# A change to a kernel

A Trainium2 kernel in raw Bass. Each change is traced through the code before it is run; then its result is given, and at the end why.

## The inputs

The reference program's inputs, by name, type and shape:

~~~text
L0_attn_x: float32 [2, 1024, 256]
L0_attn_Wqk: float32 [256, 256]
L0_attn_bqk: float32 [256]
L0_attn_Wv: float32 [256, 256]
L0_attn_bv: float32 [256]
L0_attn_Wu: float32 [256, 256]
L0_attn_bu: float32 [256]
L0_attn_Wo: float32 [256, 256]
L0_attn_bo: float32 [256]
L0_attn_ln_g: float32 [256]
L0_attn_ln_b: float32 [256]
L0_ffn_gate_w: float32 [8, 256]
L0_ffn_w1: float32 [8, 512, 256]
L0_ffn_w2: float32 [8, 256, 512]
L0_ffn_w3: float32 [8, 512, 256]
~~~

## The kernel

This version passes the check below. Parts that the changes do not touch are left out, as marked.

~~~python
import math
from contextlib import ExitStack
import concourse.bass as bass
from concourse import mybir
F32 = mybir.dt.float32
F16 = mybir.dt.float16
I32 = mybir.dt.int32
ALU = mybir.AluOpType
ACT = mybir.ActivationFunctionType
AX = mybir.AxisListType
P = 128
D = 256
KD = D // P
TOKENS = 2048
BATCHES = 2
TT = TOKENS // P
TB = TT // BATCHES
NP = TT // 2
HD = 16
E = 8
I = 512
IC = I // P
TOPK = 2
ST = TOPK * TOKENS // P + E - 1
PADS = ST - TOPK * TOKENS // P
WCOLS = 2 * KD * I + IC * D
W1, W3, W2 = 0, KD * I, 2 * KD * I
ROW = D + 2
AC = E + 4 * D
GATE, WU, WQ, WO = 0, E, E + D, E + 3 * D
SCALE = 64.0
K_SCALE = SCALE
V_SCALE = 2.0 * SCALE
KV_SCALE = 1.0 / K_SCALE
EPS = 1e-5
BIG = 1e30
CH = 4
XM = CH + (TT - CH) // 2
DVE_TURNED = (5, 9, 13)
DVE_LO = 13
POOL_COLS = W2 * 3 // 4
NEWTON = 3
ROUTE_WORDS = 3 * TT * E + 2 * TOPK * TT * E + 6 * TT + TOPK * TT + E * TT + 5 * E + E * E \
    + ST * (E - 1) + ST + PADS * E + PADS
RSQRT_OPS = 2 + 3 * NEWTON
def build(nc, x, wattn, wexp, params, bias_rows, out):
    ctx = ExitStack()
    with ctx:
        def sb(name, shape, dt=F32):
            return ctx.enter_context(nc.sbuf_tensor(name, shape, dt))
        def psum(name):
            return ctx.enter_context(nc.psum_tensor(name, [P, 512], F32))
        def sem(name):
            return ctx.enter_context(nc.semaphore(name))
        def view(base, start, shape, dt=F32):
            n = 1
            for s in shape:
                n *= s
            words = n if dt != F16 else n // 2
            v = base[:, start:start + words]
            if dt != F32:
                v = v.bitcast(dt)
            if len(shape) == 2:
                v = v.rearrange("p (a b) -> p a b", b=shape[1])
            if len(shape) == 3:
                v = v.rearrange("p (a b c) -> p a b c", b=shape[1], c=shape[2])
            return v
        regions = sb("regions", [P, (E + 2) * WCOLS])
        w16 = regions[:, 0:E * WCOLS].bitcast(F16).rearrange("p (e h c) -> p e h c", e=E, h=2)
        attn32 = view(regions, 9 * WCOLS, [KD * AC])
        wa16 = sb("wa16", [P, 2, KD * AC], F16)
        area = sb("area", [P, TT * D])
        xrow = sb("xrow", [P, TT, ROW])
        xT = sb("xT", [P, TT, 2 * KD, P], F16)
        uT = xT[:, :, :, :].rearrange("p t c i -> p (t c i)").bitcast(F32)
        kT = sb("kT", [P, TT, 2 * KD, P], F16)
        xn32 = kT[:, :, :, :].rearrange("p t c i -> p (t c i)").bitcast(F32).rearrange("p (t d) -> p t d", d=D)
        padrow = sb("padrow", [P, ROW])
        qv_bias = sb("qv_bias", [2, 2 * D])
        qv_bias32 = sb("qv_bias32", [2, 2 * D])
        qv_bias16 = sb("qv_bias16", [2, 2 * D], F16)
        row_no = sb("row_no", [2, 1])
        o_bias = sb("o_bias", [P, D])
        par = sb("par", [P, 3, KD])
        ident = sb("ident", [P, P], F16)
        strict = sb("strict", [P, P], F16)
        ones = sb("ones", [P, P], F16)
        kv_mask = sb("kv_mask", [P, P])
        rev = sb("rev", [P, E])
        before = sb("before", [P, E, E])
# ... lines 91 to 101 left out
        padslot = sb("padslot", [P, PADS], I32)
# ... lines 103 to 106 left out
        newton = sb("newton", [P, 2, TT])
        shift = sb("shift", [P, TT])
        kv32 = [view(area, 512 * r, [2 * D]) for r in range(CH)]
        krow = view(area, 2048, [CH, 2 * D], F16)
        n32 = view(area, 512, [2, D])
        n16 = view(area, 1024, [2, 2 * D], F16)
        yT = view(area, 1536, [KD, 2 * P])
        z32 = view(area, 2048, [KD * 2 * P])
        z16 = view(area, 2560, [2, KD * 2 * P], F16)
        fin = view(area, 3072, [2, D])
        stats2 = view(area, 3584, [2, 6])
        mv2 = view(area, 3600, [2, 2])
        rstd2 = view(area, 3608, [2])
        stage = regions[:, E * WCOLS:(E + 2) * WCOLS]
        xg = [view(stage, 256 * r, [2 * KD, P], F16) for r in range(4)]
        meta = [view(stage, 1024 + 4 * r, [2]) for r in range(4)]
        s32 = [view(stage, 1040 + 512 * r, [I]) for r in range(2)]
        h32 = [view(stage, 2064 + 512 * r, [I]) for r in range(2)]
        h16 = [view(stage, 3088 + 512 * r, [2, I], F16) for r in range(2)]
        ysb = [view(stage, 4112 + 256 * r, [D]) for r in range(2)]
        hT = [view(stage, 4624 + 512 * r, [2 * IC, P], F16) for r in range(2)]
        bank = [psum(f"bank{i}") for i in range(8)]
        ps_gate, ps_route, ps_total = bank[0], bank[1], bank[4]
        ps_qv, ps_kv = bank[2:4] + bank[6:8], bank[4:6]
        ps_x, ps_u = ps_qv, bank[0:2]
        ps_a, ps_b = bank[0:2], bank[2:4]
        ps_y = bank[4:6]
        ps_c0, ps_c1 = bank[6], bank[7]
        slots = nc.dram_tensor("slots", [ST * P, ROW], F32, kind="Internal").ap()
        x_first = sem("x_first")
        x_mid = sem("x_mid")
        x_last = sem("x_last")
        attn_loaded = sem("attn_loaded")
        bias_loaded = sem("bias_loaded")
        raw_loaded = [sem(f"raw_loaded{e}") for e in range(E)]
        pool_const = sem("pool_const")
        consts_ready = sem("consts_ready")
        log_scale_set = sem("log_scale_set")
        qv_bias_loaded = sem("qv_bias_loaded")
# ... lines 146 to 171 left out
        mask_ready = sem("mask_ready")
        totals_done = sem("totals_done")
        ranks_done = sem("ranks_done")
        gate_ready = sem("gate_ready")
        slot_ready = sem("slot_ready")
        scattered1 = [sem(f"scattered1_{g}") for g in range(TT // CH)]
        pads_scattered = sem("pads_scattered")
        gate2_placed = sem("gate2_placed")
        scattered2 = sem("scattered2")
        base_written = sem("base_written")
        qv_done = sem("qv_done")
        exps_ready = sem("exps_ready")
        kv32_ready = sem("kv32_ready")
        kh_ready = sem("kh_ready")
        kl_ready = sem("kl_ready")
        kT_done = sem("kT_done")
        kv_mm = sem("kv_mm")
        kvm_ready = sem("kvm_ready")
        kv_hi = sem("kv_hi")
# ... lines 191 to 193 left out
        hT_done = [sem(f"hT_done{r}") for r in range(2)]
        a_done = sem("a_done")
        b_done = sem("b_done")
        s_ready = sem("s_ready")
        h_ready = sem("h_ready")
        hh_ready = sem("hh_ready")
        hl_ready = sem("hl_ready")
        y_done = sem("y_done")
        y_ready = sem("y_ready")
        y_added = sem("y_added")
        u_done = sem("u_done")
        uT_ready = sem("uT_ready")
        gates_ready = sem("gates_ready")
        o_done = sem("o_done")
        c_stats = sem("c_stats")
        c_mv = sem("c_mv")
        c_rstd = sem("c_rstd")
        n_ready = sem("n_ready")
        nh_ready = sem("nh_ready")
        nl_ready = sem("nl_ready")
        nT_done = sem("nT_done")
        yT_ready = sem("yT_ready")
        z_ready = sem("z_ready")
        zh_ready = sem("zh_ready")
        zl_ready = sem("zl_ready")
        f_done = sem("f_done")
        fin_ready = sem("fin_ready")
        fin_added = sem("fin_added")
        held = sem("held")
        def wait(eng, semaphore, value):
            if not (isinstance(value, int) and value <= 0):
                eng.wait_ge(semaphore, value)
        def is_first(s):
            return isinstance(s, int) and s == 0
        def hold(eng, semaphore, value):
            eng.wait_ge(semaphore, value)
            eng.sem_inc(held, 1)
        x_tiles = x.rearrange("(t p) d -> p t d", p=P)
        out_pairs = out[0:TOKENS, :].rearrange("(i j p) d -> p i j d", j=2, p=P)
        slot_tiles = slots.rearrange("(s p) c -> p s c", p=P)
        slots16 = slots.bitcast(F16).rearrange("(s p) c -> s p c", p=P)
        xrow16 = xrow[:, :, 0:D].bitcast(F16)
        STEPS = [(2, NP // BATCHES + 1, 0), (NP // BATCHES + 1, NP + 1, 1)]
        TAIL = range(4 * (NP + 1), ST)
        block = ctx.enter_context(nc.Block())
        @block.sync
        def _(sp):
            sp.dma_start(view(area, 0, [CH, D]), x_tiles[:, 0:CH, :]).then_inc(x_first, 16)
            sp.dma_start(qv_bias[:], bias_rows[0:2 * D].partition_broadcast(2)).then_inc(qv_bias_loaded, 16)
            sp.dma_start(view(area, CH * D, [XM - CH, D]), x_tiles[:, CH:XM, :]).then_inc(x_mid, 16)
            sp.dma_start(view(area, XM * D, [TT - XM, D]), x_tiles[:, XM:TT, :]).then_inc(x_last, 16)
            sp.dma_start(attn32, wattn).then_inc(attn_loaded, 16)
            sp.dma_start(par[:], params).then_inc(bias_loaded, 16)
            sp.dma_start(o_bias[:], bias_rows[2 * D:3 * D].partition_broadcast(P)).then_inc(bias_loaded, 16)
            def load_expert(e):
                sp.dma_start(regions[:, (e + 2) * WCOLS:(e + 3) * WCOLS], wexp[e]).then_inc(raw_loaded[e], 16)
            for e in range(E - 1):
                load_expert(e)
            sp.wait_ge(attn_lo, 1 + KD)
            load_expert(E - 1)
            def transpose_k(g):
                sp.wait_ge(kl_ready, CH * (g + 1))
                sp.dma_start_transpose(kT[:, CH * g:CH * (g + 1), :, :].rearrange("p t c i -> p (t c) i"),
                                       krow[:, :, :].rearrange("p t d -> p (t d)")).then_inc(kT_done, 16)
            transpose_k(0)
            transpose_k(1)
            sp.dma_start(out[0:TOKENS, :], x).then_inc(base_written, 16)
            sp.wait_ge(consts_ready, 1)
            sp.dma_start(out[TOKENS:TOKENS + P, :], padrow[:, 0:D]).then_inc(base_written, 16)
            transpose_k(2)
            for g in range(TT // CH):
                sp.wait_ge(scattered1[g], 16 * CH)
            sp.wait_ge(pads_scattered, 16 * PADS)
            sp.wait_ge(scattered2, 16 * TT)
            sp.wait_ge(w_lo, E - 2)
            def load_x(t, r, first=False):
                if not first:
                    hold(sp, b_done, t - 3)
                sp.dma_start_transpose(
                    xg[r], slots16[bass.ds(t, 1), :, 0:2 * D].rearrange("a p c -> (a p) c")
                ).then_inc(xg_loaded[r], 16)
            def slot_step(t, r, first=False, more=True):
                r2 = r % 2
                hold(sp, hl_ready, t + 1)
                if not (first and r < 2):
                    hold(sp, y_done, t - 1)
                sp.dma_start_transpose(hT[r2], h16[r2][:, :, :].rearrange("p h i -> p (h i)")
                                       ).then_inc(hT_done[r2], 16)
                if more:
                    load_x(t + 3, (r + 3) % 4, first and r == 0)
                if not first:
                    hold(sp, y_added, 16 * (t - 3))
                sp.dma_start(meta[r], slot_tiles[:, bass.ds(t, 1), D:ROW].rearrange("p a c -> p (a c)")
                             ).then_inc(meta_loaded[r], 16)
            for r in range(3):
                load_x(r, r, True)
            transpose_k(3)
            for r in range(4):
                slot_step(r, r, first=True)
            with sp.Fori(1, NP + 1) as s:
                for r in range(4):
                    slot_step(4 * s + r, r)
            for t in TAIL:
                slot_step(t, t % 4, more=t + 3 < ST)
            sp.wait_ge(y_added, 16 * ST)
            sp.wait_ge(fin_added, 16 * NP)
        @block.gpsimd
        def _(pool):
            g = nc.gpsimd
            g.memset(ident[:], 0.0).then_inc(pool_const, 1)
            g.memset(strict[:], 1.0).then_inc(pool_const, 1)
            g.memset(kv_mask[:], KV_SCALE / (K_SCALE * V_SCALE)).then_inc(pool_const, 1)
            g.memset(before[:], 1.0).then_inc(pool_const, 1)
            g.memset(padrow[:], 0.0).then_inc(pool_const, 1)
            g.memset(ones[:], 1.0).then_inc(pool_const, 1)
            g.iota(rev[:], pattern=[[-1, E]], base=E, channel_multiplier=0,
                   allow_small_or_imprecise_dtypes=True).then_inc(pool_const, 1)
            g.iota(step128[:], pattern=[[P, TT]], base=0, channel_multiplier=0,
                   allow_small_or_imprecise_dtypes=True).then_inc(pool_const, 1)
            g.iota(tile_no[:], pattern=[[1, ST]], base=0, channel_multiplier=0,
                   allow_small_or_imprecise_dtypes=True).then_inc(pool_const, 1)
            g.iota(pad_no[:], pattern=[[P, PADS]], base=0, channel_multiplier=1,
                   allow_small_or_imprecise_dtypes=True).then_inc(pool_const, 1)
            g.iota(xrow[:, :, D:D + 1].bitcast(I32), pattern=[[P, TT], [0, 1]], base=0,
                   channel_multiplier=1).then_inc(pool_const, 1)
            g.iota(row_no[:], pattern=[[0, 1]], base=0, channel_multiplier=1,
                   allow_small_or_imprecise_dtypes=True).then_inc(pool_const, 1)
            pool.wait_ge(pool_const, 12)
            g.affine_select(out=ident[:], in_=ident[:], compare_op=ALU.not_equal, fill=1.0, base=0,
                            pattern=[[-1, P]], channel_multiplier=1).then_inc(pool_const, 1)
            g.affine_select(out=strict[:], in_=strict[:], compare_op=ALU.is_gt, fill=0.0, base=0,
                            pattern=[[1, P]], channel_multiplier=-1).then_inc(pool_const, 1)
            g.affine_select(out=before[:], in_=before[:], compare_op=ALU.is_gt, fill=0.0, base=0,
                            pattern=[[1, E], [-1, E]], channel_multiplier=0).then_inc(pool_const, 1)
            blocks = kv_mask[:, :].rearrange("p (g d) -> p g d", d=HD)
            g.affine_select(out=blocks, in_=blocks, compare_op=ALU.is_ge, fill=0.0, base=0,
                            pattern=[[-HD, P // HD], [0, HD]], channel_multiplier=1).then_inc(pool_const, 1)
            g.iota(padrow[:, D:D + 1].bitcast(I32), pattern=[[0, 1]], base=TOKENS,
                   channel_multiplier=1).then_inc(pool_const, 1)
            pool.wait_ge(pool_const, 17)
            g.affine_select(out=blocks, in_=blocks, compare_op=ALU.is_ge, fill=0.0, base=HD - 1,
                            pattern=[[HD, P // HD], [0, HD]], channel_multiplier=-1).then_inc(consts_ready, 1)
            pool.wait_ge(qv_bias_loaded, 16)
            g.tensor_scalar(qv_bias[:, 0:D], qv_bias[:, 0:D], SCALE, SCALE, ALU.mult, ALU.add
                            ).then_inc(bias_scaled, 1)
            g.tensor_scalar(qv_bias[:, D:2 * D], qv_bias[:, D:2 * D], SCALE, None, ALU.mult
                            ).then_inc(bias_scaled, 1)
            for t in range(DVE_LO):
                pool.wait_ge(xh_ready, t + 1)
                g.tensor_tensor(xrow16[:, t, D:2 * D], xn32[:, t, :], xrow16[:, t, 0:D],
                                ALU.subtract).then_inc(xl_ready, 1)
            pool.wait_ge(bias_hi, 1)
            g.tensor_scalar(qv_bias32[:], qv_bias16[:], row_no[:, 0:1], None, ALU.mult).then_inc(bias_lo, 1)
            pool.wait_ge(bias_lo, 1)
            g.tensor_tensor(qv_bias16[:], qv_bias[:], qv_bias32[:], ALU.subtract).then_inc(bias_lo, 1)
            pool.wait_ge(w_scaled, 1)
            g.tensor_tensor(w16[:, 0, 1, 0:POOL_COLS], regions[:, 2 * WCOLS:2 * WCOLS + POOL_COLS],
                            w16[:, 0, 0, 0:POOL_COLS], ALU.subtract).then_inc(w_lo_pool, 1)
            def scatter(index, row):
                return g.indirect_dma_start(slots, bass.IndirectOffsetOnAxis(ap=index, axis=0), row, None)
            pool.wait_ge(slot_ready, 1)
            pool.wait_ge(xl_ready, DVE_LO)
            pool.wait_ge(xl_dve, TT - DVE_LO)
            pool.wait_ge(gate_ready, 2)
            for t in range(TT):
                scatter(slot[:, 0, t:t + 1], xrow[:, t, :]).then_inc(scattered1[t // CH], 16)
            pool.wait_ge(slot_ready, 2)
            for c in range(PADS):
                scatter(padslot[:, c:c + 1], padrow[:]).then_inc(pads_scattered, 16)
            for c in range(TT // CH):
                pool.wait_ge(gate2_placed, c + 1)
                for t in range(CH * c, CH * (c + 1)):
                    scatter(slot[:, 1, t:t + 1], xrow[:, t, :]).then_inc(scattered2, 16)
            def add_expert(t, r, r2):
                hold(pool, y_ready, t + 1)
                g.indirect_dma_start(out, bass.IndirectOffsetOnAxis(ap=meta[r][:, 0:1].bitcast(I32), axis=0),
                                     ysb[r2], None, compute_op=ALU.add).then_inc(y_added, 16)
                pool.wait_ge(y_added, 16 * (t + 1))
            def add_attention(p):
                hold(pool, fin_ready, p + 1)
                g.dma_start(out_pairs[:, bass.ds(p, 1), :, :].rearrange("p a j d -> p (a j) d"), fin,
                            accum_op=ALU.add).then_inc(fin_added, 16)
                pool.wait_ge(fin_added, 16 * (p + 1))
            def step(s):
                add_expert(4 * s, 0, 0)
                add_expert(4 * s + 1, 1, 1)
                if not is_first(s):
                    add_attention(s - 1)
                add_expert(4 * s + 2, 2, 0)
                add_expert(4 * s + 3, 3, 1)
            pool.wait_ge(base_written, 32)
            step(0)
            step(1)
            for lo, hi, b in STEPS:
                with pool.Fori(lo, hi) as s:
                    step(s)
            for t in TAIL:
                add_expert(t, t % 4, t % 2)
        @block.scalar
        def _(act):
            a = nc.scalar
            act.wait_ge(log_scale_set, 1)
            a.activation(warm[:], log_scale[:], ACT.Exp).then_inc(warm_done, 1)
            act.wait_ge(bias_scaled, 2)
            a.activation(qv_bias16[:], qv_bias[:], ACT.Copy).then_inc(bias_hi, 1)
            def x_hi(t):
                act.wait_ge(xn_ready, t + 1)
                a.activation(xrow16[:, t, 0:D], xn32[:, t, :], ACT.Copy).then_inc(xh_ready, 1)
            def xT_out(t):
                act.wait_ge(x_turned, t + 1)
                a.activation(xT[:, t, :, :].rearrange("p c i -> p (c i)"), ps_x[t % CH][:],
                             ACT.Copy).then_inc(xT_act, 1)
            act.wait_ge(shift_ready, 1)
            for t in range(CH):
                a.activation(xn32[:, t, :], view(area, t * D, [D]), ACT.Identity, bias=shift[:, t:t + 1],
                             scale=rstd[:, t:t + 1]).then_inc(xn_ready, 1)
                x_hi(t)
            for t in range(CH):
                xT_out(t)
            act.wait_ge(attn_loaded, 16)
            a.activation(wa16[:, 0, :], attn32, ACT.Copy, scale=SCALE).then_inc(attn_hi, 1)
            x_hi(CH)
            x_hi(CH + 1)
# ... lines 417 to 423 left out
            def raw(e):
                return regions[:, (e + 2) * WCOLS:(e + 3) * WCOLS]
            def hi(e):
                act.wait_ge(raw_loaded[e], 16)
                a.activation(w16[:, e, 0, :], raw(e), ACT.Copy, scale=SCALE).then_inc(w_hi, 1)
            hi(0)
            act.wait_ge(w_hi, 1)
            part = raw(0)[:, 0:POOL_COLS]
            a.activation(part, part, ACT.Copy, scale=SCALE).then_inc(w_scaled, 1)
            act.wait_ge(gap_ready, 1)
            a.activation(gate2[:], gap_in[:], ACT.Exp, scale=1.0 / SCALE).then_inc(gexp_ready, 1)
            hi(1)
            def exps(i):
                for r in range(CH):
# ... lines 438 to 442 left out
                    a.activation(kv32[r][:, 0:D], ps_qv[r][:, 0:D], ACT.Exp, bias=log_scale[:, 0:1],
                                 scale=1.0 / SCALE).then_inc(exps_ready, 1)
                    a.activation(kv32[r][:, D:2 * D], ps_qv[r][:, D:2 * D], ACT.Tanh, scale=0.5 / SCALE
                                 ).then_inc(exps_ready, 1)
            def halves(i, tiles=range(CH)):
                if i > 0:
                    act.wait_ge(kT_done, 16 * i)
                for r in tiles:
                    t = CH * i + r
                    act.wait_ge(kv32_ready, 2 * (t + 1))
                    a.activation(krow[:, r, 0:D], kv32[r][:, 0:D], ACT.Copy, bias=-SCALE
                                 ).then_inc(kh_ready, 1)
                    a.activation(kv32[r][:, 0:D], kv32[r][:, 0:D], ACT.Copy, bias=-SCALE
                                 ).then_inc(kh_ready, 1)
            def kv_halves(b):
                act.wait_ge(kvm_ready, 2 * (b + 1))
                a.activation(kv16[:, b, 0, :], kvm[:, :, :].rearrange("p c d -> p (c d)"), ACT.Copy
                             ).then_inc(kv_hi, 1)
            def u_out(p):
                act.wait_ge(u_done, p + 1)
                if p == 0:
                    act.wait_ge(bias_loaded, 32)
                for c in range(KD):
                    a.activation(uT[:, (p * KD + c) * 2 * P:(p * KD + c + 1) * 2 * P],
                                 ps_u[p % 2][:, c * 2 * P:(c + 1) * 2 * P], ACT.Identity,
                                 bias=par[:, 0, c:c + 1], scale=1.0 / SCALE).then_inc(uT_ready, 1)
            exps(0)
            halves(0, range(2))
# ... lines 471 to 500 left out
            kv_halves(1)
            def silu(t, r2):
                act.wait_ge(a_done, t + 1)
                wait(act, h_ready, t - 1)
                a.activation(s32[r2], ps_a[r2][:], ACT.Silu, scale=1.0 / SCALE).then_inc(s_ready, 1)
            def h_hi(t, r2, visit2):
                act.wait_ge(h_ready, t + 1)
                wait(act, hT_done[r2], 16 * visit2)
                a.activation(h16[r2][:, 0, :], h32[r2], ACT.Copy).then_inc(hh_ready, 1)
            def y_out(t, r, r2, visit):
                act.wait_ge(y_done, t + 1)
                act.wait_ge(meta_loaded[r], 16 * (visit + 1))
                wait(act, y_added, 16 * (t - 1))
                a.activation(ysb[r2], ps_y[r2][:, 0:D], ACT.Copy, scale=meta[r][:, 1:2]
                             ).then_inc(y_ready, 1)
            def u_gates(p):
                pair = uT[:, bass.ds(p * KD * 2 * P, KD * 2 * P)]
                if is_first(p):
                    act.wait_ge(uT_ready, KD * NP)
                a.activation(pair, pair, ACT.Silu).then_inc(gates_ready, 1)
            def n_hi(p):
                act.wait_ge(n_ready, 2 * (p + 1))
                if is_first(p):
                    act.wait_ge(kT_done, 16 * (TT // CH))
                wait(act, nT_done, p)
                a.activation(n16[:, :, 0:D], n32, ACT.Copy).then_inc(nh_ready, 1)
            def y_norm(p):
                act.wait_ge(nT_done, p + 1)
                wait(act, z_ready, p)
                for c in range(KD):
                    a.activation(yT[:, c, :], ps_c0[:, c * 2 * P:(c + 1) * 2 * P], ACT.Identity,
                                 bias=par[:, 2, c:c + 1], scale=par[:, 1, c:c + 1]).then_inc(yT_ready, 1)
            def z_hi(p):
                act.wait_ge(z_ready, p + 1)
                wait(act, f_done, p)
                a.activation(z16[:, 0, :], z32, ACT.Copy).then_inc(zh_ready, 1)
            def step(s, b):
                t = 4 * s
                p = None if is_first(s) else s - 1
                silu(t, 0)
                h_hi(t, 0, 2 * s)
                if p is not None:
                    u_gates(p)
                    y_out(t - 2, 2, 0, s - 1)
                silu(t + 1, 1)
                if p is not None:
                    n_hi(p)
                h_hi(t + 1, 1, 2 * s)
                if p is not None:
                    y_out(t - 1, 3, 1, s - 1)
                silu(t + 2, 0)
                h_hi(t + 2, 0, 2 * s + 1)
                y_out(t, 0, 0, s)
                if p is not None:
                    y_norm(p)
                    z_hi(p)
                silu(t + 3, 1)
                h_hi(t + 3, 1, 2 * s + 1)
                y_out(t + 1, 1, 1, s)
# ... lines 560 to 572 left out
        def _(dve):
            v = nc.vector
            v.memset(log_scale[:], math.log(SCALE) - 1.0).then_inc(log_scale_set, 1)
            def rsqrt(y, var, ve, sq, eps, done, call):
                n = [RSQRT_OPS * call]
                def link(instruction):
                    n[0] = n[0] + 1
                    instruction.then_inc(done, 1)
                    dve.wait_ge(done, n[0])
# ... lines 582 to 588 left out
            def norm(t0, n, call):
                for t in range(t0, t0 + n):
                    if t == CH:
                        dve.wait_ge(x_mid, 16)
                    if t == XM:
                        dve.wait_ge(x_last, 16)
                    v.bn_stats(stats[:, t, :], area[:, t * D:(t + 1) * D]).then_inc(st_done, 1)
                for t in range(t0, t0 + n):
                    dve.wait_ge(st_done, t + 1)
# ... lines 598 to 603 left out
            def rows(t0, n):
                for t in range(t0, t0 + n):
                    v.tensor_scalar(xn32[:, t, :], area[:, t * D:(t + 1) * D], rstd[:, t:t + 1], shift[:, t:t + 1],
                                    ALU.mult, ALU.add).then_inc(xn_ready, 1)
            def attn_part(chunks, c0, c1):
                def cols(u):
                    return u.rearrange("p (k c) -> p k c", c=AC)[:, chunks, c0:c1]
                v.scalar_tensor_tensor(cols(wa16[:, 1, :]), cols(attn32), SCALE, cols(wa16[:, 0, :]),
                                       ALU.mult, ALU.subtract).then_inc(attn_lo, 1)
            def x_lo_dve(t):
                dve.wait_ge(xh_ready, t + 1)
                v.tensor_tensor(xrow16[:, t, D:2 * D], xn32[:, t, :], xrow16[:, t, 0:D],
                                ALU.subtract).then_inc(xl_dve, 1)
            def xT_out_dve(t):
                dve.wait_ge(x_turned, t + 1)
                v.tensor_copy(xT[:, t, :, :].rearrange("p c i -> p (c i)"), ps_x[t % CH][:]
                              ).then_inc(xT_dve, 1)
# ... lines 621 to 633 left out
            def expert_lo(e):
                dve.wait_ge(w_hi, e + 1)
                v.scalar_tensor_tensor(w16[:, e, 1, :], regions[:, (e + 2) * WCOLS:(e + 3) * WCOLS], SCALE,
                                       w16[:, e, 0, :], ALU.mult, ALU.subtract).then_inc(w_lo, 1)
            def k_map(t):
                r = t % CH
                dve.wait_ge(exps_ready, 2 * t + 2)
                v.scalar_tensor_tensor(kv32[r][:, 0:D], kv32[r][:, 0:D], SCALE, ps_qv[r][:, 0:D],
                                       ALU.min, ALU.max).then_inc(kv32_ready, 1)
            def v_map(t):
                r = t % CH
                dve.wait_ge(exps_ready, 2 * t + 2)
                v.scalar_tensor_tensor(kv32[r][:, D:2 * D], kv32[r][:, D:2 * D], 1.0,
                                       ps_qv[r][:, D:2 * D], ALU.add, ALU.mult).then_inc(kv32_ready, 1)
            def kv_maps(i):
                for t in range(CH * i, CH * (i + 1)):
                    k_map(t)
                    v_map(t)
            at = [TT * D - ROUTE_WORDS]
            def tmp(shape):
                n = 1
                for s in shape:
                    n *= s
                at[0] += n
                return view(area, at[0] - n, shape)
            count = [0]
            def chain(instruction, meanwhile=None, t=0):
                count[0] += 1
                instruction.then_inc(route_step, 1)
                if meanwhile:
                    meanwhile(t)
                dve.wait_ge(route_step, count[0])
# ... lines 666 to 677 left out
            def per_tile(u):
                return u.unsqueeze(2).broadcast_to([P, TT, E])
            def per_expert(u):
                return u.unsqueeze(1).broadcast_to([P, TT, E])
            dve.wait_ge(consts_ready, 1)
            dve.wait_ge(scores_done, TT)
            sc = ps_gate[:, 0:TT * E].rearrange("p (t e) -> p t e", e=E)
# ... lines 685 to 690 left out
            chain(v.tensor_reduce(second, sc2, AX.X, ALU.max))
            v.tensor_tensor(gap_in[:], second, first, ALU.subtract).then_inc(gap_ready, 1)
            chain(v.tensor_tensor(hit2, sc2, per_tile(second), ALU.is_equal))
            chain(v.tensor_tensor(pick, hit2, per_expert(rev[:]), ALU.mult))
            chain(v.tensor_reduce(i2, pick, AX.X, ALU.max))
            chain(v.tensor_tensor(hit2, per_expert(rev[:]), per_tile(i2), ALU.is_equal))
            v.tensor_tensor(m16[:], hit1, hit2, ALU.add).then_inc(mask_ready, 1)
            def first_expert_rest(_):
                dve.wait_ge(w_hi, 1)
                v.scalar_tensor_tensor(w16[:, 0, 1, POOL_COLS:WCOLS],
                                       regions[:, 2 * WCOLS + POOL_COLS:3 * WCOLS], SCALE,
                                       w16[:, 0, 0, POOL_COLS:WCOLS], ALU.mult, ALU.subtract
                                       ).then_inc(w_lo_0, 1)
            dve.wait_ge(gexp_ready, 1)
            chain(v.tensor_scalar(ge1, gate2[:], SCALE, SCALE, ALU.mult, ALU.add))
            chain(v.reciprocal(gap, ge1))
            v.tensor_copy(xrow[:, :, D + 1:D + 2], gap.unsqueeze(2)).then_inc(gate_ready, 1)
            v.tensor_tensor(gate2[:], gate2[:], gap, ALU.mult).then_inc(gate_ready, 1)
            dve.wait_ge(totals_done, 1)
# ... lines 710 to 731 left out
            chain(v.tensor_reduce(padn, padf, AX.X, ALU.add))
            v.tensor_tensor(padslot[:], padn, pad_no[:], ALU.add).then_inc(slot_ready, 1)
            chain(v.tensor_tensor(end, base, tiles, ALU.add), k_map, 2)
            chain(v.tensor_tensor(expf, end[:, 0:E - 1].unsqueeze(1).broadcast_to([P, ST, E - 1]),
# ... lines 736 to 738 left out
            def k_lo(i):
                for r in range(CH):
                    t = CH * i + r
                    dve.wait_ge(kh_ready, 2 * (t + 1))
                    v.tensor_tensor(krow[:, r, D:2 * D], kv32[r][:, 0:D], krow[:, r, 0:D],
                                    ALU.subtract).then_inc(kl_ready, 1)
            def kv_blocks(b):
                dve.wait_ge(kv_mm, TB * (b + 1))
                if b > 0:
                    dve.wait_ge(kv_ready, b)
                for c in range(KD):
                    v.tensor_tensor(kvm[:, c, :], ps_kv[c][:, 0:P], kv_mask[:], ALU.mult
                                    ).then_inc(kvm_ready, 1)
            def kv_lo(b):
                dve.wait_ge(kv_hi, b + 1)
                v.tensor_tensor(kv16[:, b, 1, :], kvm[:, :, :].rearrange("p c d -> p (c d)"),
                                kv16[:, b, 0, :], ALU.subtract).then_inc(kv_ready, 1)
            def second_gates(c):
                dve.wait_ge(scattered1[c], 16 * CH)
                v.tensor_copy(xrow[:, CH * c:CH * (c + 1), D + 1:D + 2],
                              gate2[:, CH * c:CH * (c + 1)].unsqueeze(2)).then_inc(gate2_placed, 1)
            v_map(3)
            expert_lo(1)
            k_lo(0)
            expert_lo(2)
            kv_maps(1)
            expert_lo(3)
            k_lo(1)
            for c in range(3):
# ... lines 768 to 780 left out
            kv_lo(1)
            def h_mul(t, r2):
                dve.wait_ge(b_done, t + 1)
                dve.wait_ge(s_ready, t + 1)
                wait(dve, hh_ready, t - 1)
                v.scalar_tensor_tensor(h32[r2], ps_b[r2][:], 1.0 / SCALE, s32[r2],
                                       ALU.mult, ALU.mult).then_inc(h_ready, 1)
            def h_lo(t, r2):
                dve.wait_ge(hh_ready, t + 1)
                v.tensor_tensor(h16[r2][:, 1, :], h32[r2], h16[r2][:, 0, :], ALU.subtract
                                ).then_inc(hl_ready, 1)
            def center(p):
# ... lines 793 to 795 left out
                for j in range(2):
                    v.bn_stats(stats2[:, j, :], ps_c1[:, j * D:(j + 1) * D]).then_inc(c_stats, 1)
                for j in range(2):
                    hold(dve, c_stats, 2 * p + j + 1)
# ... lines 800 to 806 left out
            def n_lo(p):
                dve.wait_ge(nh_ready, p + 1)
                v.tensor_tensor(n16[:, :, D:2 * D], n32, n16[:, :, 0:D], ALU.subtract
                                ).then_inc(nl_ready, 1)
            def z_mul(p):
                dve.wait_ge(yT_ready, 2 * (p + 1))
                dve.wait_ge(gates_ready, p + 1)
                v.tensor_tensor(z32, yT[:, :, :].rearrange("p c t -> p (c t)"),
                                uT[:, bass.ds(p * KD * 2 * P, KD * 2 * P)], ALU.mult).then_inc(z_ready, 1)
            def z_lo(p):
                dve.wait_ge(zh_ready, p + 1)
                v.tensor_tensor(z16[:, 1, :], z32, z16[:, 0, :], ALU.subtract).then_inc(zl_ready, 1)
            def finish(p):
                dve.wait_ge(f_done, p + 1)
                wait(dve, fin_added, 16 * p)
                v.scalar_tensor_tensor(fin, ps_c1[:, :].rearrange("p (j d) -> p j d", d=D), 1.0 / SCALE,
                                       o_bias[:].unsqueeze(1).broadcast_to([P, 2, D]),
                                       ALU.mult, ALU.add).then_inc(fin_ready, 1)
            def step(s, b):
                t = 4 * s
                p = None if is_first(s) else s - 1
                h_mul(t, 0)
                h_lo(t, 0)
                if p is not None:
                    center(p)
                h_mul(t + 1, 1)
                h_lo(t + 1, 1)
                if p is not None:
                    n_lo(p)
                h_mul(t + 2, 0)
                h_lo(t + 2, 0)
                if p is not None:
                    z_mul(p)
                    z_lo(p)
                h_mul(t + 3, 1)
                h_lo(t + 3, 1)
                if p is not None:
                    finish(p)
            dve.wait_ge(w_lo, E - 1)
            step(0, 0)
            step(1, 0)
            for lo, hi, b in STEPS:
                with dve.Fori(lo, hi) as s:
                    step(s, b)
            for t in TAIL:
                h_mul(t, t % 2)
                h_lo(t, t % 2)
        @block.tensor
        def _(pe):
            mm = nc.tensor.matmul
            PASSES = ((0, 0), (0, 1), (1, 0))
            def turn_x(t):
                if t < DVE_LO:
                    pe.wait_ge(xl_ready, t + 1)
                else:
                    pe.wait_ge(xl_dve, t + 1 - DVE_LO)
                if t >= CH:
# ... lines 864 to 868 left out
            def wait_xT(t):
                if t in DVE_TURNED:
                    pe.wait_ge(xT_dve, DVE_TURNED.index(t) + 1)
                else:
                    pe.wait_ge(xT_act, t + 1 - sum(u < t for u in DVE_TURNED))
            def score(t):
                wait_xT(t)
                for k in range(KD):
                    for n, (w, d) in enumerate(PASSES):
                        last = mm(ps_gate[:, t * E:(t + 1) * E], xT[:, t, KD * d + k, :],
                                  wa16[:, w, k * AC + GATE:k * AC + GATE + E],
                                  start=(k == 0 and n == 0), stop=(k == KD - 1 and n == 2))
                last.then_inc(scores_done, 1)
            pe.wait_ge(consts_ready, 1)
            for t in range(TT):
                turn_x(t)
# ... lines 885 to 890 left out
            def qv(t):
                r = t % CH
                wait(pe, kv32_ready, 2 * (t + 1 - CH))
                mm(ps_qv[r][:], ones[0:2, :], qv_bias16[:], start=True, stop=False)
                for k in range(KD):
                    for n, (w, d) in enumerate(PASSES):
                        last = mm(ps_qv[r][:], xT[:, t, KD * d + k, :],
                                  wa16[:, w, k * AC + WQ:k * AC + WQ + 2 * D],
                                  start=False, stop=(k == KD - 1 and n == 2))
                last.then_inc(qv_done, 1)
# ... lines 901 to 954 left out
            def expert_of(t):
                return pe.value_load(tile_expert[0:1, bass.ds(t, 1)], min_val=0, max_val=E - 1)
# ... lines 957 to 989 left out
            def turn(p):
                pe.wait_ge(nl_ready, p + 1)
                wait(pe, yT_ready, 2 * p)
                for c in range(KD):
                    for j in range(2):
                        for w in range(2):
                            last = mm(ps_c0[:, c * 2 * P + j * P:c * 2 * P + (j + 1) * P],
                                      n16[:, j, w * D + c * P:w * D + (c + 1) * P], ident[:],
                                      start=(w == 0), stop=(w == 1))
                last.then_inc(nT_done, 1)
            def project(p):
# ... lines 1001 to 1009 left out
                last.then_inc(f_done, 1)
            def step(s, b):
                t = 4 * s
                p = None if is_first(s) else s - 1
                hidden(t, 0, 0, s)
                if p is not None:
                    down(t - 2, 0, 2 * s - 1)
                    if is_first(p):
                        pe.wait_ge(kT_done, 16 * (TT // CH))
                        pe.wait_ge(kv_ready, BATCHES)
                    q_kv(p, b)
                hidden(t + 1, 1, 1, s)
                if p is not None:
                    down(t - 1, 1, 2 * s - 1)
                hidden(t + 2, 2, 0, s)
                down(t, 0, 2 * s)
                if p is not None:
                    turn(p)
                hidden(t + 3, 3, 1, s)
                down(t + 1, 1, 2 * s)
                if p is not None:
                    project(p)
# ... lines 1032 to 1034 left out
            pe.wait_ge(w_lo, E - 1)
            pe.wait_ge(uT_ready, 2 * NP)
            step(0, 0)
            step(1, 0)
# ... lines 1039 to 1046 left out
def kernel(**inputs):
# ... lines 1048 to 1050 left out
    def get(name):
        return np.ascontiguousarray(inputs["L0_" + name])
# ... lines 1053 to 1056 left out
    def chunks(w):
        e, k, m = w.shape
        return w.reshape(e, k // P, P, m).transpose(0, 2, 1, 3).reshape(e, P, k // P * m)
    wexp = np.concatenate([chunks(get("ffn_w1").transpose(0, 2, 1)), chunks(get("ffn_w3").transpose(0, 2, 1)),
                           chunks(get("ffn_w2").transpose(0, 2, 1))], axis=2)
    params = np.stack([get(n).reshape(KD, P).T for n in ("attn_bu", "attn_ln_g", "attn_ln_b")], axis=1)
    bias_rows = np.concatenate([get("attn_bqk"), get("attn_bv"), get("attn_bo")])
    arrays = {"x": x.reshape(TOKENS, D), "wattn": wattn, "wexp": wexp, "params": params,
              "bias_rows": bias_rows}
    arrays = {n: np.ascontiguousarray(a) for n, a in arrays.items()}
    nc = bacc.Bacc("TRN2", target_bir_lowering=False, num_devices=1)
    args = [nc.dram_tensor(n, a.shape, mybir.dt.from_np(a.dtype), kind="ExternalInput").ap()
            for n, a in arrays.items()]
    out = nc.dram_tensor("out", (TOKENS + P, D), F32, kind="ExternalOutput").ap()
    build(nc, *args, out)
    r = run_bass_kernel_spmd(nc, [arrays], core_ids=[0])
    return r.results[0]["out"][0:TOKENS].reshape(shape)
~~~

## The check

Each version is built for the chip and then run in the instruction-level simulator with its race detector on. The run must end, and the outputs must be finite and agree with the reference within bounds. A version can fail by a data race, a semaphore race, a deadlock, NaN or inf, wrong values, a read of memory that it has not written, or a refusal by the build. The simulator fills memory that was never written with NaN and refuses most reads of bytes that still belong to an earlier tile.

## Change 1, to the kernel above

~~~diff
--- before.py
+++ after.py
@@ -76,6 +76,7 @@
         kT = sb("kT", [P, TT, 2 * KD, P], F16)
         xn32 = kT[:, :, :, :].rearrange("p t c i -> p (t c i)").bitcast(F32).rearrange("p (t d) -> p t d", d=D)
         padrow = sb("padrow", [P, ROW])
+        second_row = sb("second_row", [P, TT], I32)
         qv_bias = sb("qv_bias", [2, 2 * D])
         qv_bias32 = sb("qv_bias32", [2, 2 * D])
         qv_bias16 = sb("qv_bias16", [2, 2 * D], F16)
@@ -113,7 +114,6 @@
         yT = view(area, 1536, [KD, 2 * P])
         z32 = view(area, 2048, [KD * 2 * P])
         z16 = view(area, 2560, [2, KD * 2 * P], F16)
-        fin = view(area, 3072, [2, D])
         stats2 = view(area, 3584, [2, 6])
         mv2 = view(area, 3600, [2, 2])
         rstd2 = view(area, 3608, [2])
@@ -124,6 +124,9 @@
         h32 = [view(stage, 2064 + 512 * r, [I]) for r in range(2)]
         h16 = [view(stage, 3088 + 512 * r, [2, I], F16) for r in range(2)]
         ysb = [view(stage, 4112 + 256 * r, [D]) for r in range(2)]
+        ysb += [view(area, 3072 + 256 * r, [D]) for r in range(2)]
+        xb = xrow[:, :, :].rearrange("p t d -> p (t d)")[:, 0:TT * D]
+        parts = [view(regions, TT * D * k, [TT * D]) for k in range(TOPK)]
         hT = [view(stage, 4624 + 512 * r, [2 * IC, P], F16) for r in range(2)]
         bank = [psum(f"bank{i}") for i in range(8)]
         ps_gate, ps_route, ps_total = bank[0], bank[1], bank[4]
@@ -133,6 +136,7 @@
         ps_y = bank[4:6]
         ps_c0, ps_c1 = bank[6], bank[7]
         slots = nc.dram_tensor("slots", [ST * P, ROW], F32, kind="Internal").ap()
+        chosen = nc.dram_tensor("chosen", [TOPK * TOKENS + P, D], F32, kind="Internal").ap()
         x_first = sem("x_first")
         x_mid = sem("x_mid")
         x_last = sem("x_last")
@@ -178,7 +182,6 @@
         pads_scattered = sem("pads_scattered")
         gate2_placed = sem("gate2_placed")
         scattered2 = sem("scattered2")
-        base_written = sem("base_written")
         qv_done = sem("qv_done")
         exps_ready = sem("exps_ready")
         kv32_ready = sem("kv32_ready")
@@ -200,7 +203,12 @@
         hl_ready = sem("hl_ready")
         y_done = sem("y_done")
         y_ready = sem("y_ready")
-        y_added = sem("y_added")
+        y_placed = [sem(f"y_placed{r}") for r in range(4)]
+        x_back = sem("x_back")
+        xb_ready = sem("xb_ready")
+        part_loaded = [[sem(f"part_loaded{k}_{g}") for g in range(4)] for k in range(TOPK)]
+        sum_ready = sem("sum_ready")
+        parts_added = sem("parts_added")
         u_done = sem("u_done")
         uT_ready = sem("uT_ready")
         gates_ready = sem("gates_ready")
@@ -218,7 +226,7 @@
         zl_ready = sem("zl_ready")
         f_done = sem("f_done")
         fin_ready = sem("fin_ready")
-        fin_added = sem("fin_added")
+        out_stored = sem("out_stored")
         held = sem("held")
         def wait(eng, semaphore, value):
             if not (isinstance(value, int) and value <= 0):
@@ -229,7 +237,11 @@
             eng.wait_ge(semaphore, value)
             eng.sem_inc(held, 1)
         x_tiles = x.rearrange("(t p) d -> p t d", p=P)
-        out_pairs = out[0:TOKENS, :].rearrange("(i j p) d -> p i j d", j=2, p=P)
+        out_tiles = out.rearrange("(t p) d -> p t d", p=P)
+        chosen_tiles = [chosen[TOKENS * k:TOKENS * (k + 1), :].rearrange("(t p) d -> p t d", p=P)
+                        for k in range(TOPK)]
+        def fin(p):
+            return uT[:, bass.ds(p * KD * 2 * P, KD * 2 * P)]
         slot_tiles = slots.rearrange("(s p) c -> p s c", p=P)
         slots16 = slots.bitcast(F16).rearrange("(s p) c -> s p c", p=P)
         xrow16 = xrow[:, :, 0:D].bitcast(F16)
@@ -257,14 +269,12 @@
                                        krow[:, :, :].rearrange("p t d -> p (t d)")).then_inc(kT_done, 16)
             transpose_k(0)
             transpose_k(1)
-            sp.dma_start(out[0:TOKENS, :], x).then_inc(base_written, 16)
-            sp.wait_ge(consts_ready, 1)
-            sp.dma_start(out[TOKENS:TOKENS + P, :], padrow[:, 0:D]).then_inc(base_written, 16)
             transpose_k(2)
             for g in range(TT // CH):
                 sp.wait_ge(scattered1[g], 16 * CH)
             sp.wait_ge(pads_scattered, 16 * PADS)
             sp.wait_ge(scattered2, 16 * TT)
+            sp.dma_start(xb.rearrange("p (t d) -> p t d", d=D), x_tiles).then_inc(x_back, 16)
             sp.wait_ge(w_lo, E - 2)
             def load_x(t, r, first=False):
                 if not first:
@@ -272,7 +282,7 @@
                 sp.dma_start_transpose(
                     xg[r], slots16[bass.ds(t, 1), :, 0:2 * D].rearrange("a p c -> (a p) c")
                 ).then_inc(xg_loaded[r], 16)
-            def slot_step(t, r, first=False, more=True):
+            def slot_step(t, visit, r, first=False, more=True):
                 r2 = r % 2
                 hold(sp, hl_ready, t + 1)
                 if not (first and r < 2):
@@ -282,21 +292,30 @@
                 if more:
                     load_x(t + 3, (r + 3) % 4, first and r == 0)
                 if not first:
-                    hold(sp, y_added, 16 * (t - 3))
+                    hold(sp, y_placed[r], 16 * visit)
                 sp.dma_start(meta[r], slot_tiles[:, bass.ds(t, 1), D:ROW].rearrange("p a c -> p (a c)")
                              ).then_inc(meta_loaded[r], 16)
             for r in range(3):
                 load_x(r, r, True)
             transpose_k(3)
             for r in range(4):
-                slot_step(r, r, first=True)
+                slot_step(r, 0, r, first=True)
             with sp.Fori(1, NP + 1) as s:
                 for r in range(4):
-                    slot_step(4 * s + r, r)
+                    slot_step(4 * s + r, s, r)
             for t in TAIL:
-                slot_step(t, t % 4, more=t + 3 < ST)
-            sp.wait_ge(y_added, 16 * ST)
-            sp.wait_ge(fin_added, 16 * NP)
+                slot_step(t, t // 4, t % 4, more=t + 3 < ST)
+            for r in range(4):
+                sp.wait_ge(y_placed[r], 16 * ((ST + 3 - r) // 4))
+            for g in range(4):
+                for k in range(TOPK):
+                    sp.dma_start(parts[k][:, CH * g * D:CH * (g + 1) * D].rearrange("p (t d) -> p t d", d=D),
+                                 chosen_tiles[k][:, CH * g:CH * (g + 1), :]).then_inc(part_loaded[k][g], 16)
+            for p in range(NP):
+                sp.wait_ge(sum_ready, p + 1)
+                sp.dma_start(out_tiles[:, 2 * p:2 * p + 2, :], fin(p).rearrange("p (j d) -> p j d", d=D)
+                             ).then_inc(out_stored, 16)
+            sp.wait_ge(out_stored, 16 * NP)
         @block.gpsimd
         def _(pool):
             g = nc.gpsimd
@@ -328,9 +347,10 @@
             blocks = kv_mask[:, :].rearrange("p (g d) -> p g d", d=HD)
             g.affine_select(out=blocks, in_=blocks, compare_op=ALU.is_ge, fill=0.0, base=0,
                             pattern=[[-HD, P // HD], [0, HD]], channel_multiplier=1).then_inc(pool_const, 1)
-            g.iota(padrow[:, D:D + 1].bitcast(I32), pattern=[[0, 1]], base=TOKENS,
+            g.iota(second_row[:], pattern=[[P, TT]], base=TOKENS, channel_multiplier=1).then_inc(pool_const, 1)
+            g.iota(padrow[:, D:D + 1].bitcast(I32), pattern=[[0, 1]], base=TOPK * TOKENS,
                    channel_multiplier=1).then_inc(pool_const, 1)
-            pool.wait_ge(pool_const, 17)
+            pool.wait_ge(pool_const, 18)
             g.affine_select(out=blocks, in_=blocks, compare_op=ALU.is_ge, fill=0.0, base=HD - 1,
                             pattern=[[HD, P // HD], [0, HD]], channel_multiplier=-1).then_inc(consts_ready, 1)
             pool.wait_ge(qv_bias_loaded, 16)
@@ -361,34 +381,22 @@
             for c in range(PADS):
                 scatter(padslot[:, c:c + 1], padrow[:]).then_inc(pads_scattered, 16)
             for c in range(TT // CH):
-                pool.wait_ge(gate2_placed, c + 1)
+                pool.wait_ge(gate2_placed, 2 * (c + 1))
                 for t in range(CH * c, CH * (c + 1)):
                     scatter(slot[:, 1, t:t + 1], xrow[:, t, :]).then_inc(scattered2, 16)
-            def add_expert(t, r, r2):
+            pool.wait_ge(x_back, 16)
+            for t in range(TT):
+                g.tensor_tensor(xb[:, t * D:(t + 1) * D], xb[:, t * D:(t + 1) * D], o_bias[:], ALU.add
+                                ).then_inc(xb_ready, 1)
+            def place(t, r):
                 hold(pool, y_ready, t + 1)
-                g.indirect_dma_start(out, bass.IndirectOffsetOnAxis(ap=meta[r][:, 0:1].bitcast(I32), axis=0),
-                                     ysb[r2], None, compute_op=ALU.add).then_inc(y_added, 16)
-                pool.wait_ge(y_added, 16 * (t + 1))
-            def add_attention(p):
-                hold(pool, fin_ready, p + 1)
-                g.dma_start(out_pairs[:, bass.ds(p, 1), :, :].rearrange("p a j d -> p (a j) d"), fin,
-                            accum_op=ALU.add).then_inc(fin_added, 16)
-                pool.wait_ge(fin_added, 16 * (p + 1))
-            def step(s):
-                add_expert(4 * s, 0, 0)
-                add_expert(4 * s + 1, 1, 1)
-                if not is_first(s):
-                    add_attention(s - 1)
-                add_expert(4 * s + 2, 2, 0)
-                add_expert(4 * s + 3, 3, 1)
-            pool.wait_ge(base_written, 32)
-            step(0)
-            step(1)
-            for lo, hi, b in STEPS:
-                with pool.Fori(lo, hi) as s:
-                    step(s)
+                g.indirect_dma_start(chosen, bass.IndirectOffsetOnAxis(ap=meta[r][:, 0:1].bitcast(I32), axis=0),
+                                     ysb[r], None).then_inc(y_placed[r], 16)
+            with pool.Fori(0, NP + 1) as s:
+                for r in range(4):
+                    place(4 * s + r, r)
             for t in TAIL:
-                add_expert(t, t % 4, t % 2)
+                place(t, t % 4)
         @block.scalar
         def _(act):
             a = nc.scalar
@@ -510,8 +518,8 @@
             def y_out(t, r, r2, visit):
                 act.wait_ge(y_done, t + 1)
                 act.wait_ge(meta_loaded[r], 16 * (visit + 1))
-                wait(act, y_added, 16 * (t - 1))
-                a.activation(ysb[r2], ps_y[r2][:, 0:D], ACT.Copy, scale=meta[r][:, 1:2]
+                wait(act, y_placed[r], 16 * visit)
+                a.activation(ysb[r], ps_y[r2][:, 0:D], ACT.Copy, scale=meta[r][:, 1:2]
                              ).then_inc(y_ready, 1)
             def u_gates(p):
                 pair = uT[:, bass.ds(p * KD * 2 * P, KD * 2 * P)]
@@ -755,6 +763,8 @@
                                 kv16[:, b, 0, :], ALU.subtract).then_inc(kv_ready, 1)
             def second_gates(c):
                 dve.wait_ge(scattered1[c], 16 * CH)
+                v.tensor_copy(xrow[:, CH * c:CH * (c + 1), D:D + 1].bitcast(I32),
+                              second_row[:, CH * c:CH * (c + 1)].unsqueeze(2)).then_inc(gate2_placed, 1)
                 v.tensor_copy(xrow[:, CH * c:CH * (c + 1), D + 1:D + 2],
                               gate2[:, CH * c:CH * (c + 1)].unsqueeze(2)).then_inc(gate2_placed, 1)
             v_map(3)
@@ -818,9 +828,9 @@
                 v.tensor_tensor(z16[:, 1, :], z32, z16[:, 0, :], ALU.subtract).then_inc(zl_ready, 1)
             def finish(p):
                 dve.wait_ge(f_done, p + 1)
-                wait(dve, fin_added, 16 * p)
-                v.scalar_tensor_tensor(fin, ps_c1[:, :].rearrange("p (j d) -> p j d", d=D), 1.0 / SCALE,
-                                       o_bias[:].unsqueeze(1).broadcast_to([P, 2, D]),
+                if is_first(p):
+                    dve.wait_ge(xb_ready, TT)
+                v.scalar_tensor_tensor(fin(p), ps_c1[:, :], 1.0 / SCALE, xb[:, bass.ds(p * 2 * D, 2 * D)],
                                        ALU.mult, ALU.add).then_inc(fin_ready, 1)
             def step(s, b):
                 t = 4 * s
@@ -851,6 +861,14 @@
             for t in TAIL:
                 h_mul(t, t % 2)
                 h_lo(t, t % 2)
+            dve.wait_ge(fin_ready, NP)
+            for p in range(NP):
+                for k in range(TOPK):
+                    dve.wait_ge(part_loaded[k][p // 2], 16)
+                both = [parts[k][:, 2 * p * D:2 * (p + 1) * D] for k in range(TOPK)]
+                v.tensor_tensor(both[0], both[0], both[1], ALU.add).then_inc(parts_added, 1)
+                dve.wait_ge(parts_added, p + 1)
+                v.tensor_tensor(fin(p), fin(p), both[0], ALU.add).then_inc(sum_ready, 1)
         @block.tensor
         def _(pe):
             mm = nc.tensor.matmul
~~~

### Trace

1. The diff, in order.
- `second_row` [P, TT] I32 is new, 64 bytes per partition.
- The `fin` view at area 3072 goes. `ysb` grows to four entries, two of them at area 3072 and 3328. `xb` covers 4096 words of `xrow`, and `parts` covers regions 0 to 8192.
- DRAM `chosen` has 4224 rows. `base_written`, `y_added` and `fin_added` go. `y_placed[4]`, `x_back`, `xb_ready`, `part_loaded`, `sum_ready`, `parts_added` and `out_stored` come in. `fin(p)` is now a slice of `uT`.
- sync: the base copies into `out` are removed, x is reloaded into `xb`, the meta wait becomes `y_placed[r]`, and part loads and final stores are added.
- gpsimd: a `second_row` iota, a pad row base of 4096, 16 adds of `o_bias`, and plain scatters into `chosen`.
- scalar: `y_out` uses `ysb[r]` and `y_placed[r]`.
- vector: `second_gates` also writes the row number, `finish` writes `fin(p)`, and a closing sum loop is added.

2. `pool_const`: 12 increments precede the first wait. Three affine_selects and the `blocks` one make 16, and the two iotas make 18. `pool.wait_ge(pool_const, 18)` matches. DVE reads `second_row` after its `consts_ready` wait, so that read is ordered.

3. Does `second_gates` change rows still being scattered? It first waits `scattered1[c]` at 64, which is all four DMAs of the group. It then makes two increments, and Pool waits `2 * (c + 1)`: 2, 4, 6, 8. The values go up to 4095, exact in VectorE's fp32 arithmetic. First choices keep rows 0 to 2047 and second choices get 2048 to 4095, so every row of both `chosen_tiles` is written.

4. `xb` over `xrow`: the x reload comes after all of `scattered1`, `pads_scattered` and `scattered2`. PE's turns of `xrow16` precede `scores_done`, which DVE awaits before routing, and routing precedes the scatters. No reader remains. 4096 words fit in 16*258 = 4128. Pool waits `x_back` at 16 before its in-place adds, and `finish(0)` waits `xb_ready` at 16.

5. Pool now reads `o_bias`. Who orders that read after the `o_bias` DMA? That DMA increments `bias_loaded`, and the printed wait for 32 is ACT's in `u_out(0)`. Pool has no direct wait. Issue earlier on the SP queue is not completion: the Trainium skill's DMA page says completion is not FIFO per issuing engine.

An indirect path exists if `u_out(0)` precedes `halves(2)` on ACT: `kh_ready`, then DVE's `kl_ready`, then SP's `transpose_k(2)` waiting for 12, then `x_back`, then Pool. The relevant ACT sequence, after `halves(0, range(2))`, is left out. `u_out(0)` frees PSUM and reuses the first two xT tiles, so an early place is plausible but not shown. In time, o_bias is loaded near the start and read after all routing, so the value has landed. The ordering itself stays open.

6. `ysb[2]` and `ysb[3]` at area 3072 to 3584: `krow` ends at 3072, `z16` ends at 3072, and `stats2` starts at 3584. Routing temporaries start at 4096 - 1631 = 2465 and overlap. DVE finishes routing before `expert_lo(1)`, and PE's slot loop waits `w_lo` at 7 before any `y_done`. ACT therefore writes there only after routing.

7. Slot reuse: tile t = 4s + r has visit s. At s = 0, `wait` skips zero. At s = 4, r = 1, tile 17 waits `y_placed[1]` at 64, so tiles 1, 5, 9 and 13 have landed. `y_out(t - 2, 2, 0, s - 1)` is tile 4(s-1)+2, visit s-1, which agrees. SP's meta reload waits the same count. Only one DMA per semaphore is in flight, since place(t+4) needs `y_ready` from a `y_out` that waited for place(t). Counts cannot be met by a mixture.

8. Pool's loop covers s = 0 to 8, tiles 0 to 35; TAIL is 36, 37, 38. The final waits use (39+3-r)//4 = 10, 10, 10, 9. Residues 0, 1 and 2 have 10 tiles and residue 3 has 9.

9. Removed per-DMA waits: can two placements touch the same row? Real rows are unique. Pad n = 128c + p carries row 4096 + p, and consecutive pads in one tile are distinct modulo 128, so a single DMA names a row once. Whole pad tiles at the end, if routing leaves several, each name rows 4096 to 4223, and `y_placed[0]` to `y_placed[2]` do not order tiles 36, 37 and 38 among themselves. These writes carry zeros, the pad gate being 0.0, and no load reads those rows. Values are unaffected. A detector resolving indirect rows could report this write-write overlap. Treating the whole tensor as touched would also object to the unwaited scatters into `slots`, which pass; their rows are all distinct, however, so they do not settle the matter.

10. `fin(p)` over `uT`: `z_mul(p)` reads the slice and precedes `finish(p)` on DVE through `z_ready`, ACT, `zl_ready`, PE and `f_done` (project is partly left out). `u_gates` on ACT wrote it before `gates_ready`. Each p has its own 512 words, so removing the `fin_added` wait loses nothing. Operands are SBUF 512, PSUM 512, SBUF 512, with one PSUM input, legal on VectorE.

11. `parts` over the weights: regions 0 to 8192 hold w16 of experts 0, 1 and part of 2. SP loads only after all `y_placed`, which follow every `y_done`, hence PE's last reads. The loads read `chosen` after all its writes have landed.

12. The closing sum: DVE waits `fin_ready` at 8 and both `part_loaded` at 16 for group p//2; pair 7 uses group 3, tiles 14 and 15. `parts_added` at p + 1 separates the two adds. SP stores after `sum_ready` and ends on 128. The total is x + o_bias + attention + both expert rows, as before. The pad rows of `out` are never written, but the return slices 0 to 2048.

13. Deadlock: x_back needs the scatters and what SP waits for before them, `transpose_k(2)`'s `kl_ready` at 12 included. Pool's adds need x_back and `o_bias`, not the slot loop. Placements need `y_ready`, whose `y_placed` waits refer to tiles four earlier, already issued. No cycle appears.

14. Weighing: counts, layouts and arithmetic close. Two orderings remain open, the `o_bias` read by Pool and the overlapping pad rows, and both would appear as a data race if reported. The riskiest new access is Pool's `o_bias` read, closed if ACT's `if p == 0: act.wait_ge(bias_loaded, 32)` precedes the third k group. A pass is the likelier forecast, with a data race second.

Verdict before the run: it passes the check (chance of passing: 64 in 100).

### Result

The version failed with a data race.

~~~text
RaceCondition: Single-core race (core 0)
WRITE(chosen) without proper synchronization with prior op WRITE(chosen) that updates y_placed3 to 144, but this WRITE only waited on y_placed3 >= 128. Both are SDMA packets (numbered per (queue, engine) ring, over the whole run, in the order their producers registered them): prior is packet #74 on SWDGE queue 0 (qPoolDynamic) engine 8; current is packet #75 on SWDGE queue 0 (qPoolDynamic) engine 8: same ring (engine 8), but no packet from #74 up to (not including) #75 carries DMB or WB, and a bit on the later packet itself orders nothing before it. Remedy: DMB or WB on the earlier packet (or  [cut]
Prior Instruction I-516 :  PL DMACopy out=[dt.float32@chosen_set:[[256, 4224], [1, 256]]] in=[dt.float32@area_set+3328:[[4096, 128], [1, 256]], dt.int32@regions_set+25612:[[30720, 128], [1, 1]], R[Pool_last_index_514]] queue=qPoolDynamic mode=Copy oob_is_err=True cce_op=AluOpType.bypass single_packet=False ant_dge_precooked=False  update:S[y_placed3]+=16
Current Instruction I-523 :  PL DMACopy out=[dt.float32@chosen_set:[[256, 4224], [1, 256]]] in=[dt.float32@regions_set+28688:[[30720, 128], [1, 256]], dt.int32@regions_set+25600:[[30720, 128], [1, 1]], R[Pool_last_index_521]] queue=qPoolDynamic mode=Copy oob_is_err=True cce_op=AluOpType.bypass single_packet=False ant_dge_precooked=False  update:S[y_placed0]+=16
~~~

## Trying a fix

Step 9 found it. The prior write is tile 35 (`ysb[3]`, `y_placed3` to 144); the current one is tile 36 (`ysb[0]`), knowing only 128. Both likely hold pads naming shared rows `TOPK * TOKENS + p`. Distinct rows keep placements wait-free; shifted windows of `padrow` supply them.

~~~diff
--- before.py
+++ after.py
@@ -76,5 +76,5 @@
         kT = sb("kT", [P, TT, 2 * KD, P], F16)
         xn32 = kT[:, :, :, :].rearrange("p t c i -> p (t c i)").bitcast(F32).rearrange("p (t d) -> p t d", d=D)
-        padrow = sb("padrow", [P, ROW])
+        padrow = sb("padrow", [P, D + 2 * PADS])
         second_row = sb("second_row", [P, TT], I32)
         qv_bias = sb("qv_bias", [2, 2 * D])
@@ -137,5 +137,5 @@
         ps_c0, ps_c1 = bank[6], bank[7]
         slots = nc.dram_tensor("slots", [ST * P, ROW], F32, kind="Internal").ap()
-        chosen = nc.dram_tensor("chosen", [TOPK * TOKENS + P, D], F32, kind="Internal").ap()
+        chosen = nc.dram_tensor("chosen", [TOPK * TOKENS + PADS * P, D], F32, kind="Internal").ap()
         x_first = sem("x_first")
         x_mid = sem("x_mid")
@@ -349,5 +349,6 @@
                             pattern=[[-HD, P // HD], [0, HD]], channel_multiplier=1).then_inc(pool_const, 1)
             g.iota(second_row[:], pattern=[[P, TT]], base=TOKENS, channel_multiplier=1).then_inc(pool_const, 1)
-            g.iota(padrow[:, D:D + 1].bitcast(I32), pattern=[[0, 1]], base=TOPK * TOKENS,
+            pad_rows = padrow[:, D:D + 2 * PADS].rearrange("p (c w) -> p c w", w=2)
+            g.iota(pad_rows[:, :, 0:1].bitcast(I32), pattern=[[P, PADS], [0, 1]], base=TOPK * TOKENS,
                    channel_multiplier=1).then_inc(pool_const, 1)
             pool.wait_ge(pool_const, 18)
@@ -380,5 +381,5 @@
             pool.wait_ge(slot_ready, 2)
             for c in range(PADS):
-                scatter(padslot[:, c:c + 1], padrow[:]).then_inc(pads_scattered, 16)
+                scatter(padslot[:, c:c + 1], padrow[:, 2 * c:2 * c + ROW]).then_inc(pads_scattered, 16)
             for c in range(TT // CH):
                 pool.wait_ge(gate2_placed, 2 * (c + 1))
~~~

The 896 pads get rows 4096 to 4991, so no two placements share a row. Window c has its number at column 256 and a zero gate at 257; earlier numbers inside it read as small finite fp16 values, multiplied by that zero. `padrow` grows by 48 bytes per partition and `pool_const` stays 18. Remaining risks are the strided iota, the offset source window, and a fault hidden in the closing loads or sums. A pass is likelier. Chance of passing: 80 in 100.

The patched version passed the check.

The run confirms that distinct pad rows remove the reported race and that the shifted `padrow` windows pass the check; the patched version was not run on a chip. It cures the fault and adds no wait, so placements still overlap. It gives up 48 bytes per partition and 768 more rows in `chosen`. No other printed place repeats the slip. Pool's `o_bias` read was left alone.

## Why change 1 failed

On one ring, with no wait for the earlier one's completion between them, a later packet's write is not ordered after the write of an earlier packet unless a packet from the earlier one up to (not including) the later one carries DMB or WB. The Trainium skill's DMA page agrees: of two DMAs through one engine, the later may complete before the earlier has finished writing, and the order to rely on is a wait for the earlier one's completion semaphore. In the starting kernel `pool.wait_ge(y_added, 16 * (t + 1))` protected repeated pad rows.

On a chip only the checker objects: pads have gate 0.0 and `chosen_tiles` never reads those rows.

The trace in hindsight. Step 9 met the fault and named the report as possible, but weighed it by "Values are unaffected". The check counts a data race whatever the values are. It also limited the overlap to tiles 36, 37 and 38, though tile 35 could carry pads too.

The loop that scatters the one `padrow` for each of the `PADS` = 7 columns, and the deleted wait on `y_added`, showed before the run that pads share rows with up to four placements in flight. The detector evidently resolves rows: a whole-tensor rule would have objected at tiles 0 and 1.

Step 14 ranked the `o_bias` read as the riskiest access. The patched version keeps that read, and its run reported nothing. The counts of steps 2, 6, 7, 8 and 11 hold on recount.

To carry over. When a change drops the wait after each indirect scatter, check whether any destination row, dummy rows included, repeats across DMAs that can now be in flight together. Rows that nobody reads still make a write-write race for this check, so give the DMAs that can be in flight together different rows, or keep a wait between those that share one.
